# Second residual add moved from the Scalar engine to the Vector engine, with the identity matmul dropped and the Vector schedule rearranged

A Trainium2 kernel in raw Bass, reviewed for correctness before it was run.

## The reference

~~~python
import numpy as np
import jax
import jax.numpy as jnp
def _softmax(x, axis=-1):
    return jax.nn.softmax(x, axis=axis)
def _gelu(x):
    return jax.nn.gelu(x, approximate=True)
def _silu(x):
    return jax.nn.silu(x)
def _sigmoid(x):
    return jax.nn.sigmoid(x)
def _layernorm(x, axis=-1, eps=1e-05):
    m = jnp.mean(x, axis=axis, keepdims=True)
    v = jnp.var(x, axis=axis, keepdims=True)
    return (x - m) / jnp.sqrt(v + eps)
def _scatter_add(tgt, idx, src, axis=0):
    return tgt.at[idx].add(src)
def _segment_sum(src, seg, n):
    return jax.ops.segment_sum(src, seg, n)
kernel_name = 'mk_vit_tower_d1_tok_img256_r4_248e32'
def setup_inputs(seed: int=0):
    np.random.seed(seed)
    _w = jnp.asarray
    def _rec_inputs():
        import jax
        import jax.numpy as jnp
        _rk = jax.random.key(seed)
        x = -0.000125008 + 0.999885 * jax.random.normal(jax.random.fold_in(_rk, 1), (32, 64, 64, 64), jnp.float32)
        return x
    x = _rec_inputs()
    def _L0_tok_setup():
        import jax, jax.numpy as jnp
        import numpy as np
        B, C, H, W = (32, 64, 64, 64)
        STRIDE, HEADS = (4, 8)
        def _ln(x, w, b):
            mu = x.mean(-1, keepdims=True)
            var = ((x - mu) ** 2).mean(-1, keepdims=True)
            return (x - mu) * jax.lax.rsqrt(var + 1e-05) * w + b
        key = jax.random.key(seed)
        ks = jax.random.split(key, 4)
        return {'features': jax.random.normal(ks[0], (B, C, H, W), dtype=jnp.float32), 'ln_q_w': jnp.ones((C,), jnp.float32), 'ln_q_b': jnp.zeros((C,), jnp.float32), 'Wq': jax.random.normal(ks[1], (C, C), dtype=jnp.float32) * 0.02, 'ln_kv_w': jnp.ones((C,), jnp.float32), 'ln_kv_b': jnp.zeros((C,), jnp.float32), 'Wkv': jax.random.normal(ks[2], (2 * C, C), dtype=jnp.float32) * 0.02, 'proj_w': jax.random.normal(ks[3], (C, C), dtype=jnp.float32) * 0.02, 'proj_b': jnp.zeros((C,), jnp.float32), 'conv_stride': STRIDE, 'num_heads': HEADS}
    _L0_tok_all = _L0_tok_setup()
    _L0_tok_in = {k: v for k, v in _L0_tok_all.items() if k in ('ln_q_w', 'ln_q_b', 'Wq', 'ln_kv_w', 'ln_kv_b', 'Wkv', 'proj_w', 'proj_b')}
    del _L0_tok_all
    def _L0_attn_setup():
        import jax, jax.numpy as jnp
        import numpy as np
        from jax import lax
        def _scan_combine(c1, c2):
            a1, b1 = c1
            a2, b2 = c2
            return (a1 * a2, a2 * b1 + b2)
        key = jax.random.key(seed)
        ks = jax.random.split(key, 6)
        B, L, Cin, N, Cout = (4, 1024, 64, 128, 64)
        s = 0.02
        return {'x': jax.random.normal(ks[0], (B, L, Cin), dtype=jnp.float32), 'Wx': jax.random.normal(ks[1], (Cin, N), dtype=jnp.float32) * s, 'bx': jnp.zeros((N,), dtype=jnp.float32), 'Wbc': jax.random.normal(ks[2], (Cin, 2 * N), dtype=jnp.float32) * s, 'bbc': jnp.zeros((2 * N,), dtype=jnp.float32), 'Wd': jax.random.normal(ks[3], (Cin, N), dtype=jnp.float32) * s, 'bd': jnp.zeros((N,), dtype=jnp.float32), 'Wy': jax.random.normal(ks[4], (N, Cout), dtype=jnp.float32) * s, 'by': jnp.zeros((Cout,), dtype=jnp.float32)}
    _L0_attn_all = _L0_attn_setup()
    _L0_attn_in = {k: v for k, v in _L0_attn_all.items() if k in ('Wx', 'bx', 'Wbc', 'bbc', 'Wd', 'bd', 'Wy', 'by')}
    del _L0_attn_all
    def _L0_ffn_setup():
        import jax, jax.numpy as jnp
        import numpy as np
        INPUT_WIDTH = 64
        DEPTH = 7
        OUTPUT_WIDTH = 64
        N_NODES = 2 ** (DEPTH + 1) - 1
        key = jax.random.key(seed)
        k_x, k_w1, k_w2 = jax.random.split(key, 3)
        init1 = 1.0 / np.sqrt(INPUT_WIDTH)
        x = jax.random.normal(k_x, (2, 256, INPUT_WIDTH), dtype=jnp.float32)
        w1s = jax.random.uniform(k_w1, (N_NODES, INPUT_WIDTH), jnp.float32, -init1, init1)
        b1s = jnp.zeros((N_NODES,), jnp.float32)
        w2s = jax.random.uniform(k_w2, (N_NODES, INPUT_WIDTH, OUTPUT_WIDTH), jnp.float32, -init1, init1)
        b2s = jnp.zeros((N_NODES, OUTPUT_WIDTH), jnp.float32)
        return {'x': x, 'w1s': w1s, 'b1s': b1s, 'w2s': w2s, 'b2s': b2s}
    _L0_ffn_all = _L0_ffn_setup()
    _L0_ffn_in = {k: v for k, v in _L0_ffn_all.items() if k in ('w1s', 'b1s', 'w2s', 'b2s')}
    del _L0_ffn_all
    return {'x': x, 'L0_tok_ln_q_w': _L0_tok_in['ln_q_w'], 'L0_tok_ln_q_b': _L0_tok_in['ln_q_b'], 'L0_tok_Wq': _L0_tok_in['Wq'], 'L0_tok_ln_kv_w': _L0_tok_in['ln_kv_w'], 'L0_tok_ln_kv_b': _L0_tok_in['ln_kv_b'], 'L0_tok_Wkv': _L0_tok_in['Wkv'], 'L0_tok_proj_w': _L0_tok_in['proj_w'], 'L0_tok_proj_b': _L0_tok_in['proj_b'], 'L0_attn_Wx': _L0_attn_in['Wx'], 'L0_attn_bx': _L0_attn_in['bx'], 'L0_attn_Wbc': _L0_attn_in['Wbc'], 'L0_attn_bbc': _L0_attn_in['bbc'], 'L0_attn_Wd': _L0_attn_in['Wd'], 'L0_attn_bd': _L0_attn_in['bd'], 'L0_attn_Wy': _L0_attn_in['Wy'], 'L0_attn_by': _L0_attn_in['by'], 'L0_ffn_w1s': _L0_ffn_in['w1s'], 'L0_ffn_b1s': _L0_ffn_in['b1s'], 'L0_ffn_w2s': _L0_ffn_in['w2s'], 'L0_ffn_b2s': _L0_ffn_in['b2s']}
def reference(x, L0_tok_ln_q_w, L0_tok_ln_q_b, L0_tok_Wq, L0_tok_ln_kv_w, L0_tok_ln_kv_b, L0_tok_Wkv, L0_tok_proj_w, L0_tok_proj_b, L0_attn_Wx, L0_attn_bx, L0_attn_Wbc, L0_attn_bbc, L0_attn_Wd, L0_attn_bd, L0_attn_Wy, L0_attn_by, L0_ffn_w1s, L0_ffn_b1s, L0_ffn_w2s, L0_ffn_b2s):
    import jax
    import jax.numpy as jnp
    def _L0_tok_ref(features, ln_q_w, ln_q_b, Wq, ln_kv_w, ln_kv_b, Wkv, proj_w, proj_b, conv_stride, num_heads):
        import jax, jax.numpy as jnp
        import numpy as np
        B, C, H, W = (32, 64, 64, 64)
        STRIDE, HEADS = (4, 8)
        def _ln(x, w, b):
            mu = x.mean(-1, keepdims=True)
            var = ((x - mu) ** 2).mean(-1, keepdims=True)
            return (x - mu) * jax.lax.rsqrt(var + 1e-05) * w + b
        s = conv_stride
        b, c, hh, ww = features.shape
        h, w = (hh // s, ww // s)
        hw, n, d = (h * w, s * s, c // num_heads)
        scale = c ** (-0.5)
        x = features.reshape(b, c, h, s, w, s)
        reduce_feats = x.mean((3, 5)).reshape(b, c, hw).transpose(0, 2, 1)
        unf = x.transpose(0, 1, 2, 4, 3, 5).reshape(b, c, hw, n).transpose(0, 2, 3, 1)
        q = _ln(reduce_feats, ln_q_w, ln_q_b) @ Wq.T
        q = q.reshape(b, hw, num_heads, d).transpose(0, 2, 1, 3)
        kv = _ln(unf, ln_kv_w, ln_kv_b) @ Wkv.T
        kv = kv.reshape(b, hw, n, 2, num_heads, d).transpose(3, 0, 4, 1, 2, 5)
        k, v = (kv[0], kv[1])
        attn = jax.nn.softmax(jnp.einsum('bhpd,bhpnd->bhpn', q * scale, k), axis=-1)
        aggre = jnp.einsum('bhpn,bhpnd->bhpd', attn, v)
        aggre = aggre.transpose(0, 2, 1, 3).reshape(b, hw, c)
        return reduce_feats + aggre @ proj_w.T + proj_b
    def _L0_attn_ref(x, Wx, bx, Wbc, bbc, Wd, bd, Wy, by):
        import jax, jax.numpy as jnp
        import numpy as np
        from jax import lax
        def _scan_combine(c1, c2):
            a1, b1 = c1
            a2, b2 = c2
            return (a1 * a2, a2 * b1 + b2)
        x_proj = x @ Wx + bx
        BC = x @ Wbc + bbc
        delta = x @ Wd + bd
        Bm, C = jnp.split(BC, 2, axis=-1)
        A_bar = jnp.exp(-jax.nn.softplus(delta))
        B_bar = (1.0 - A_bar) * Bm
        u = B_bar * x_proj
        _, h = lax.associative_scan(_scan_combine, (A_bar, u), axis=1)
        y = C * h
        return y @ Wy + by
    def _L0_ffn_ref(x, w1s, b1s, w2s, b2s):
        import jax, jax.numpy as jnp
        import numpy as np
        INPUT_WIDTH = 64
        DEPTH = 7
        OUTPUT_WIDTH = 64
        N_NODES = 2 ** (DEPTH + 1) - 1
        B, S, D = x.shape
        flat_x = x.reshape(B * S, D)
        T = flat_x.shape[0]
        current = jnp.zeros((T,), dtype=jnp.int32)
        all_nodes = []
        all_logits = []
        for _ in range(DEPTH + 1):
            all_nodes.append(current)
            score = jnp.einsum('td,td->t', flat_x, w1s[current]) + b1s[current]
            all_logits.append(score)
            choice = ((jnp.sign(score) + 1.0) / 2.0).astype(jnp.int32)
            current = current * 2 + choice + 1
        logits = jnp.stack(all_logits, axis=1)
        path_weights = jax.nn.gelu(jnp.abs(logits), approximate=False)
        out = jnp.zeros((T, OUTPUT_WIDTH), dtype=x.dtype)
        for i in range(DEPTH + 1):
            nodes_i = all_nodes[i]
            t_i = jnp.einsum('td,tdo->to', flat_x, w2s[nodes_i]) + b2s[nodes_i]
            out = out + t_i * path_weights[:, i][:, None]
        return out.reshape(B, S, OUTPUT_WIDTH)
    h = _L0_tok_ref(x, L0_tok_ln_q_w, L0_tok_ln_q_b, L0_tok_Wq, L0_tok_ln_kv_w, L0_tok_ln_kv_b, L0_tok_Wkv, L0_tok_proj_w, L0_tok_proj_b, 4, 8)
    h = h + _L0_attn_ref(_layernorm(h, axis=-1), L0_attn_Wx, L0_attn_bx, L0_attn_Wbc, L0_attn_bbc, L0_attn_Wd, L0_attn_bd, L0_attn_Wy, L0_attn_by)
    h = h + _L0_ffn_ref(_layernorm(h, axis=-1), L0_ffn_w1s, L0_ffn_b1s, L0_ffn_w2s, L0_ffn_b2s)
    return h
_drawn_inputs = setup_inputs
def setup_inputs(seed=0):
    import zlib
    import numpy as np
    out = dict(_drawn_inputs(seed))
    spreads = {'L0_tok_ln_q_w': (1.0, 0.6),
     'L0_tok_ln_q_b': (0.0, 2.0),
     'L0_tok_ln_kv_w': (1.0, 0.2),
     'L0_tok_ln_kv_b': (0.0, 0.1),
     'L0_tok_proj_b': (0.0, 0.1),
     'L0_attn_bx': (0.0, 0.1),
     'L0_attn_bbc': (0.0, 0.1),
     'L0_attn_bd': (0.0, 0.8),
     'L0_attn_by': (0.0, 0.1),
     'L0_ffn_b1s': (0.0, 0.1),
     'L0_ffn_b2s': (0.0, 0.1)}
    factors = {'L0_attn_Wd': 3.392, 'L0_tok_Wq': 2.701}
    for name, (base, spread) in spreads.items():
        noise = np.random.default_rng([zlib.crc32(name.encode()), seed]).standard_normal(out[name].shape)
        drawn = base * np.exp(spread * noise) if base else spread * noise
        out[name] = jnp.asarray(drawn.astype(out[name].dtype))
    for name, factor in factors.items():
        out[name] = (out[name] * factor).astype(out[name].dtype)
    return out
~~~

## The kernel before

This version passed the check below.

Parts that the change does not touch are left out, as marked.

~~~python
import numpy as np
import concourse.bass as bass
from concourse import mybir
from contextlib import ExitStack
F32 = mybir.dt.float32
F32R = mybir.dt.float32r
ALU = mybir.AluOpType
ACT = mybir.ActivationFunctionType
AX = mybir.AxisListType
P = 128
B, C, HW = 32, 64, 64
S = 4
TH = HW // S
TOK = TH * TH
NP = S * S
HEADS = 8
HD = C // HEADS
PIX = HW * HW
TILES = B // 2
CH = 512
NCH = PIX // CH
ORDER = [0, 4, 2, 6, 1, 5, 3, 7]
EPS = 1e-5
NX = 3
N_ST = 128
DELTA_TOP = 80.0
BF16 = mybir.dt.bfloat16
def front(nc, ctx, banks, x):
# ... lines 29 to 49 left out
    f["proj"] = banks.enter_context(nc.psum_tensor("s_proj", [P, 2, CH], F32))
    for n in ("delta", "ln2"):
        f["bank_" + n] = banks.enter_context(nc.psum_tensor("s_" + n, [P, CH], F32))
    for n in ("zeroed loaded negated parts mask centred2 squared2 var2 ln2 rstd2 norm2 proj_bx proj_c proj_d "
              "below_top exp_delta softplus decayed one_minus gated driven scanned gated_y").split():
        f["is_" + n] = ctx.enter_context(nc.semaphore("r_" + n))
    return f
FRONT_LOADS, ZEROED = 16 * 12, 5
def half(b):
    return slice(C * b, C * b + C)
def tokenizer(nc, ctx, A, h1, avg, cen, x, f):
    def sb(name, shape, dt=F32):
        return ctx.enter_context(nc.sbuf_tensor(name, shape, dt))
    def bank(name):
        return ctx.enter_context(nc.psum_tensor(name, [P, CH], F32))
    def sem(name):
        return ctx.enter_context(nc.semaphore(name))
# ... lines 67 to 100 left out
    b_a = ctx.enter_context(nc.psum_tensor("b_a", [P, 2, CH], F32))
# ... lines 102 to 109 left out
    LOADS, CENTRED, SELECTED, MASKS, FOLDED = 16 * 6, 8, 28, 33, 7
    zeroed, loaded, masks, scaled, prod, folded, x_top, top_pooled = (sem(n) for n in
        ("w_zeroed", "w_loaded", "w_masks", "w_scaled", "w_prod", "w_folded", "x_top", "top_pooled"))
    TOP = PIX // 2
# ... lines 114 to 200 left out
    LO, HI = slice(0, C), slice(C, P)
# ... lines 202 to 209 left out
    def _(sp):
# ... lines 211 to 219 left out
        for b in range(2):
            sp.dma_start(f["w_p"][half(b), :, :], w).then_inc(loaded, 16)
        sp.dma_start(f["b_p"][:, 0:4], A["scan_biases"]).then_inc(loaded, 16)
        for b in range(2):
            sp.dma_start(f["b_p"][half(b), 4:5], A["L0_attn_by"].rearrange("(c o) -> c o", o=1)).then_inc(loaded, 16)
        sp.dma_start(f["w_y"][:, :], A["L0_attn_Wy"]).then_inc(loaded, 16)
        sp.wait_ge(f["is_zeroed"], ZEROED)
        slot_free(sp, TILES - 2)
        for b in range(2):
            sp.dma_start(f["w_d"][half(b), b, :], w[:, 3, :]).then_inc(loaded, 16)
        for b in range(2):
            sp.dma_start(f["b1"][C * b:C * b + 3, 0:NODES], A["b1r"].broadcast_to([3, NODES])).then_inc(loaded, 16)
            sp.dma_start(f["w1"][half(b), 0:NODES], A["w1T"]).then_inc(loaded, 16)
    @block.scalar
    def _(act):
# ... lines 235 to 251 left out
        def pool_bias(t):
            if not live(t):
                return
            act.wait_ge(done["pooled"], t + 1)
            a.activation(h1[:, TOK * t:TOK * t + TOK], rs2[:, 0:TOK], ACT.Identity, scale=1.0 / NP, bias=vec[:, 7:8]).then_inc(done["pooled_biased"], 1)
        def q_mean(t):
            if not live(t):
# ... lines 259 to 263 left out
        def q_ln(t):
            if not live(t):
                return
            act.wait_ge(done["q_var"], t + 1)
            a.activation(rq[:, :], rq[:, :], ACT.Ln, bias=eps[:, :]).then_inc(done["q_ln"], 1)
        def q_rstd(t):
            if not live(t):
# ... lines 271 to 273 left out
        def q_final(t):
# ... lines 275 to 281 left out
            a.activation(q4[:, t % 2, :, :].rearrange("p h (w s) -> p (h w) s", s=S),
                         qs[:, :].rearrange("p (n s) -> p n s", s=1).broadcast_to([P, TOK, S]),
                         ACT.Identity, bias=vec[:, 5:6]).then_inc(done["q_ready"], 1)
        def kv_mean(t):
            if not live(t):
# ... lines 287 to 296 left out
        def kv_ln(t):
            if not live(t):
                return
            act.wait_ge(done["kv_clamped"], t + 1)
            a.activation(rkv[:, :], rkv[:, :], ACT.Ln, bias=eps[:, :]).then_inc(done["kv_ln"], 1)
        def kv_rstd(t):
            if not live(t):
# ... lines 304 to 322 left out
        for i, w in ((0, 0), (1, 2), (2, 2)):
            a.activation(w_sc[:, i, :], w_ld[:, i, :], ACT.Identity, scale=vec[:, w:w + 1]).then_inc(scaled, 1)
        act.wait_ge(x_top, 16)
        act.wait_ge(zeroed, 3)
# ... lines 327 to 354 left out
        act.wait_ge(f["is_var2"], 1)
        a.activation(r2[:, :], b_l2[:, TOK:2 * TOK], ACT.Ln, bias=eps2[:, :]).then_inc(f["is_ln2"], 1)
        act.wait_ge(f["is_ln2"], 1)
        a.activation(r2[:, :], r2[:, :], ACT.Exp, scale=-0.5).then_inc(f["is_rstd2"], 1)
        act.wait_ge(f["is_negated"], 1)
        act.wait_ge(f["is_proj_d"], 1)
        a.activation(mag[:, :], b_d[:, :], ACT.Relu, scale=-1.0, bias=f["top_d"][:, :]).then_inc(f["is_below_top"], 1)
        act.wait_ge(f["is_below_top"], 1)
        a.activation(mag[:, :], mag[:, :], ACT.Exp, scale=-1.0, bias=f["top"][:, :]).then_inc(f["is_exp_delta"], 1)
        act.wait_ge(f["is_exp_delta"], 1)
        a.activation(mag[:, :], mag[:, :], ACT.Ln, bias=1.0).then_inc(f["is_softplus"], 1)
        act.wait_ge(f["is_softplus"], 1)
        a.activation(f["decay"][:, 0, :], mag[:, :], ACT.Exp, scale=-1.0).then_inc(f["is_decayed"], 1)
        act.wait_ge(f["is_centred2"], 2)
        a.activation(sq2[:, :], b_l2[:, 0:TOK], ACT.Square).then_inc(f["is_squared2"], 1)
        act.wait_ge(f["is_decayed"], 1)
        a.activation(f["om"][:, 0, :], f["decay"][:, 0, :], ACT.Identity, scale=-1.0, bias=1.0).then_inc(f["is_one_minus"], 1)
        act.wait_ge(f["is_var2"], 2)
        act.wait_ge(f["is_norm2"], 1)
        a.activation(r2[:, :], b_l2[:, TOK:2 * TOK], ACT.Ln, bias=eps2[:, :]).then_inc(f["is_ln2"], 1)
        act.wait_ge(f["is_ln2"], 2)
        a.activation(r2[:, :], r2[:, :], ACT.Exp, scale=-0.5).then_inc(f["is_rstd2"], 1)
# ... lines 377 to 453 left out
    def _(v):
# ... lines 455 to 570 left out
        def delta_limit():
            v.wait_ge(f["is_loaded"], FRONT_LOADS)
            d.tensor_scalar(f["top_d"][:, :], f["b_p"][:, 3:4], -1.0, DELTA_TOP, ALU.mult, ALU.add).then_inc(f["is_negated"], 1)
        def bias_parts(first):
            b1, rest, part, sel, total, parts = (f[n] for n in "b1 b1_rest b1_part b1_sel b1_sum is_parts".split())
# ... lines 576 to 597 left out
        def scan_first():
            om, decay, drive, states, y, b_p = (f[n] for n in "om decay drive states y b_p".split())
            v.wait_ge(f["is_proj_bx"], 1)
            v.wait_ge(f["is_one_minus"], 1)
            d.scalar_tensor_tensor(two(om[:, 0, :]), b_p2[:, :, 0:TOK], b_p[:, 1:2], two(om[:, 0, :]), ALU.add, ALU.mult).then_inc(f["is_gated"], 1)
            v.wait_ge(f["is_gated"], 1)
            d.scalar_tensor_tensor(two(drive[:, :]), b_p2[:, :, TOK:2 * TOK], b_p[:, 0:1], two(om[:, 0, :]), ALU.add, ALU.mult).then_inc(f["is_driven"], 1)
            v.wait_ge(f["is_driven"], 1)
            v.wait_ge(f["is_decayed"], 1)
# ... lines 607 to 610 left out
            v.wait_ge(f["is_proj_c"], 1)
            d.scalar_tensor_tensor(two(y[:, :]), b_p2[:, :, 0:TOK], b_p[:, 2:3], two(states[:, :]), ALU.add, ALU.mult).then_inc(f["is_gated_y"], 1)
        for t in range(TILES + 4):
            first = t == TILES + 2
# ... lines 615 to 651 left out
    def _(pe):
# ... lines 653 to 742 left out
        def centre_first(i):
            if i > 0:
                pe.wait_ge(f["is_norm2"], i)
            else:
                pe.wait_ge(done["v_copied"], NCH * TILES)
                pe.wait_ge(done["h1_ready"], 3)
            mm(b_l2[:, 0:TOK], cen[:, :], h1[:, TOK * i:TOK * i + TOK], start=True, stop=True).then_inc(f["is_centred2"], 1)
        def variance_first(i):
            pe.wait_ge(f["is_squared2"], i + 1)
# ... lines 752 to 811 left out
NODES = 255
LEVELS = 8
NT = TILES * 4
ROW = 144
UNITS = 12
GRP = 32
BLK = 128
TOKENS = B * TOK
NBLK = (TOKENS + GRP * (BLK - 1)) // BLK
NBLK += -NBLK % 8
X0, P0, H0, ID0 = 0, 64, 76, 140
KT = 7
REG = TOKENS // BLK + 1
SPARE = GRP * REG
CHN, QC = TILES // 2, 8
EARLY_CHUNKS = CHN - 2
EARLY = 16
LATE = NBLK - EARLY
def scan_and_route(nc, ctx, banks, A, h1, avg, cen, f, wt, gid, row0, ident, rows_d):
    def sb(name, shape, dt=F32):
        return ctx.enter_context(nc.sbuf_tensor("r_" + name, shape, dt))
    def sem(name):
        return ctx.enter_context(nc.semaphore("r_" + name))
# ... lines 835 to 856 left out
    def bank(name, n=1):
        return banks.enter_context(nc.psum_tensor("s_" + name, [P, n, CH], F32))
# ... lines 859 to 863 left out
    below_top, exp_delta, softplus, decayed, one_minus, gated, driven, scanned, gated_y = (f["is_" + n] for n in
        "below_top exp_delta softplus decayed one_minus gated driven scanned gated_y".split())
    centred3, squared3, var3, ln3, rstd3, norm3 = (sem(n + "3") for n in "centred squared var ln rstd norm".split())
    y_out, h2_ready = sem("y_out"), sem("h2_ready")
    h_rows, h_kept, x_rows, x_kept, logits, logits_kept = (sem(n) for n in "h_rows h_kept x_rows x_kept logits logits_kept".split())
    chosen, magnitudes, grouped, hot_ready, ranked, ranks_used, rank_hot, slotted, slots_ready, weights, steps, tables_ready = (sem(n) for n in
        "chosen magnitudes grouped hot_ready ranked ranks_used rank_hot slotted slots_ready weights steps tables_ready".split())
    table_part, table_sum = sem("table_part"), sem("table_sum")
    COUNTED, FLOORED, LEADS, ENDED = (1, 5), (2, 6), 7, (4, 10)
    COLUMN, SUMMED, ROWS_READY = (1, 4), (2, 5), (3, 6)
    scattered = [sem(f"scattered{q}") for q in range(2)]
    block = ctx.enter_context(nc.Block(no_gpsimd_drain=True))
    CONST_LN, CONST_ROUTE, CONST_ALL, CONST_TABLE = 2, 9, 13, 21
    COUNT, ENDS, LEAD = (slice(448 + i, 449 + i) for i in range(3))
# ... lines 878 to 881 left out
    def _(sp):
        n = 0
        def ld(dst, src):
            nonlocal n
            sp.dma_start(dst, src).then_inc(table, 16)
            n += 16
        sp.wait_ge(consts, CONST_ALL)
        spare = rows_d[SPARE * BLK:SPARE * BLK + BLK, :]
        sp.dma_start(spare, fill[:, :]).then_inc(filled, 16)
        w2 = A["w2T"]
        for l in range(6):
            k, side = l // 2, l % 2
            n0, cn = 2 ** l - 1, 2 ** l
            if l == 5:
                ld(wt[half(side), :, k, :], w2[:, n0:n0 + cn, :])
                continue
            r = GRP // cn
            for v in range(cn):
                ld(wt[half(side), v * r:(v + 1) * r, k, :], w2[:, n0 + v:n0 + v + 1, :].broadcast_to([C, r, C]))
        for side in range(2):
            ld(wt[half(side), :, 3, :], w2[:, 63:127, :].rearrange("d (g u) o -> d g u o", u=2)[:, :, side, :])
            for m in range(2):
                ld(wt[half(side), :, 4 + m, :], w2[:, 127:255, :].rearrange("d (g u) o -> d g u o", u=4)[:, :, 2 * m + side, :])
        b2 = A["L0_ffn_b2s"]
        for l in range(6):
# ... lines 907 to 923 left out
    def _(pool):
        g = nc.gpsimd
        n = [0]
        def step(ins):
            ins.then_inc(consts, 1)
            n[0] += 1
            pool.wait_ge(consts, n[0])
        step(g.memset(ident[:, :], 0.0))
        step(g.affine_select(out=ident[:, :], in_=ident[:, :], compare_op=ALU.not_equal, fill=1.0, base=0, pattern=[[-1, P]], channel_multiplier=1))
        step(g.memset(hot[:, QC, :], 0.0))
        step(g.iota(group_no[:, :], pattern=[[1, GRP]], base=0, channel_multiplier=0, allow_small_or_imprecise_dtypes=True))
# ... lines 935 to 980 left out
        def scatter(c, k):
# ... lines 982 to 987 left out
            if c < EARLY_CHUNKS - 1:
# ... lines 989 to 994 left out
                if k == 4:
                    pool.wait_ge(h2_ready, 2 * (c + 2) + 2)
                if k == 5:
                    pool.wait_ge(logits_kept, 4 * (c + 2) + 1)
# ... lines 999 to 1009 left out
    def _(act):
# ... lines 1011 to 1019 left out
        def log_var2(c, k):
# ... lines 1021 to 1024 left out
            if i > 0:
                act.wait_ge(norm2, i)
            a.activation(r2[:, :], b_l2[:, TOK:2 * TOK], ACT.Ln, bias=eps[:, :]).then_inc(ln2, 1)
        def recip_std2(c, k):
            if not live(c):
# ... lines 1030 to 1032 left out
        def delta_kept(c, k):
# ... lines 1034 to 1037 left out
            if i > 0:
                act.wait_ge(decayed, i)
            a.activation(mag[:, :], b_d[:, :], ACT.Relu, scale=-1.0, bias=top_d[:, :]).then_inc(below_top, 1)
        def delta_exp(c, k):
            if not live(c):
                return
            act.wait_ge(below_top, 2 * c + k + 1)
            a.activation(mag[:, :], mag[:, :], ACT.Exp, scale=-1.0, bias=top[:, :]).then_inc(exp_delta, 1)
        def soft_plus(c, k):
            if not live(c):
                return
            act.wait_ge(exp_delta, 2 * c + k + 1)
            a.activation(mag[:, :], mag[:, :], ACT.Ln, bias=1.0).then_inc(softplus, 1)
        def decay_exp(c, k):
            if not live(c):
                return
            i = 2 * c + k
            act.wait_ge(softplus, i + 1)
            if i > 1:
                act.wait_ge(scanned, 2 * (i - 1))
            a.activation(decay[:, i % 2, :], mag[:, :], ACT.Exp, scale=-1.0).then_inc(decayed, 1)
        def complement(c, k):
            if not live(c):
                return
            i = 2 * c + k
            act.wait_ge(decayed, i + 1)
            if i > 1:
                act.wait_ge(driven, i - 1)
            a.activation(om[:, i % 2, :], decay[:, i % 2, :], ACT.Identity, scale=-1.0, bias=1.0).then_inc(one_minus, 1)
        def residual(c, k):
            if not live(c):
                return
            i = 2 * c + k
            act.wait_ge(y_out, i + 1)
            if i > 1:
                act.wait_ge(h_rows, i - 1)
                act.wait_ge(centred3, i - 1)
            a.activation(h2[:, i % 2, :], b_p2[:, 0, TOK:2 * TOK], ACT.Identity, bias=b_p[:, 4:5]).then_inc(h2_ready, 1)
        def square3(c, k):
            if not live(c):
                return
            i = 2 * c + k
            act.wait_ge(centred3, i + 1)
            if i > 0:
                act.wait_ge(var3, i)
            a.activation(sq3[:, :], b_l3[:, 0:TOK], ACT.Square).then_inc(squared3, 1)
        def log_var3(c, k):
            if not live(c):
                return
            i = 2 * c + k
            act.wait_ge(var3, i + 1)
            if i > 0:
                act.wait_ge(norm3, i)
            a.activation(r3[:, :], b_l3[:, TOK:2 * TOK], ACT.Ln, bias=eps[:, :]).then_inc(ln3, 1)
        def recip_std3(c, k):
            if not live(c):
                return
            act.wait_ge(ln3, 2 * c + k + 1)
            a.activation(r3[:, :], r3[:, :], ACT.Exp, scale=-0.5).then_inc(rstd3, 1)
        def turned_rows(c, k, at):
            return pay[:, c % 2, 4 * k:4 * k + 4, at:at + C].rearrange("p (b f) c -> p f b c", b=2)
        def keep_h(c, k):
            if not live(c):
                return
            act.wait_ge(h_rows, 2 * c + k + 1)
            if c > 1:
                act.wait_ge(scattered[c % 2], 16 * QC * (c // 2))
# ... lines 1105 to 1115 left out
            act.wait_ge(logits, 2 * c + k + 1)
            if c > 1:
                act.wait_ge(chosen, 14 * (c - 1))
            n = 4 * k + 2 * b
            a.activation(lg[:, c % 2, n:n + 2, :], b_g[:, b, :].rearrange("p (f n) -> p f n", f=2), ACT.Copy).then_inc(logits_kept, 1)
        def path_mags(c):
            if not live(c):
                return
            q = c % 2
            act.wait_ge(chosen, 14 * c + 14)
            if c > 1:
                act.wait_ge(scattered[c % 2], 16 * QC * (c // 2))
                act.wait_ge(weights, 9 * (c - 1))
            a.activation(pay[:, q, :, P0:P0 + 6], lg[:, q, :, 0:6], ACT.Abs).then_inc(magnitudes, 1)
            a.activation(pw[:, q, :, :], lg[:, q, :, 6:8], ACT.Abs).then_inc(magnitudes, 1)
        for t in range(2, CHN + 3):
            recip_std3(t - 3, 1)
            delta_kept(t - 2, 1)
            log_var2(t - 1, 0)
            delta_exp(t - 2, 1)
            recip_std2(t - 1, 0)
            soft_plus(t - 2, 1)
            keep_logits(t - 3, 1, 1)
            keep_logits(t - 3, 1, 0)
            residual(t - 2, 0)
            decay_exp(t - 2, 1)
            complement(t - 2, 1)
            keep_h(t - 3, 0)
            delta_kept(t - 1, 0)
            square3(t - 2, 0)
            keep_x(t - 3, 0)
            square2(t - 1, 1)
            log_var3(t - 2, 0)
            keep_h(t - 3, 1)
            recip_std3(t - 2, 0)
            delta_exp(t - 1, 0)
            soft_plus(t - 1, 0)
            log_var2(t - 1, 1)
            decay_exp(t - 1, 0)
            residual(t - 2, 1)
            recip_std2(t - 1, 1)
            complement(t - 1, 0)
            keep_x(t - 3, 1)
            keep_logits(t - 2, 0, 0)
            square3(t - 2, 1)
            keep_logits(t - 2, 0, 1)
            if t - 3 < CHN - 1:
                path_mags(t - 3)
            square2(t, 0)
            log_var3(t - 2, 1)
        late["path_mags"] = lambda: path_mags(CHN - 1)
    @block.vector
    def _(v):
        d = nc.vector
        two = lambda a: a.rearrange("p (b t) -> p b t", b=2)
        def normalise2(c, k):
            if not live(c):
                return
            i = 2 * c + k
            v.wait_ge(rstd2, i + 1)
            if i > 1:
                v.wait_ge(proj_c, i - 1)
                v.wait_ge(proj_d, i - 1)
            d.tensor_tensor(xn2[:, i % 2, :], b_l2[:, 0:TOK], r2[:, :], ALU.mult).then_inc(norm2, 1)
        def gate(c, k):
# ... lines 1181 to 1184 left out
            v.wait_ge(one_minus, i + 1)
            d.scalar_tensor_tensor(two(om[:, i % 2, :]), b_p2[:, :, 0:TOK], b_p[:, 1:2], two(om[:, i % 2, :]), ALU.add, ALU.mult).then_inc(gated, 1)
        def drive_in(c, k):
            if not live(c):
                return
            i = 2 * c + k
            v.wait_ge(gated, i + 1)
            d.scalar_tensor_tensor(two(drive[:, :]), b_p2[:, :, TOK:2 * TOK], b_p[:, 0:1], two(om[:, i % 2, :]), ALU.add, ALU.mult).then_inc(driven, 1)
        def scan(c, k):
            if not live(c):
                return
            i = 2 * c + k
            v.wait_ge(driven, i + 1)
            v.wait_ge(decayed, i + 1)
            for b in range(2):
                s = slice(TOK * b, TOK * b + TOK)
                d.tensor_tensor_scan(states[:, s], decay[:, i % 2, s], drive[:, s], 0.0, ALU.mult, ALU.add).then_inc(scanned, 1)
        def gate_y(c, k):
            if not live(c):
                return
            i = 2 * c + k
            v.wait_ge(scanned, 2 * i + 2)
            v.wait_ge(proj_c, i + 1)
            if i > 0:
                v.wait_ge(y_out, i)
            d.scalar_tensor_tensor(two(y[:, :]), b_p2[:, :, 0:TOK], b_p[:, 2:3], two(states[:, :]), ALU.add, ALU.mult).then_inc(gated_y, 1)
        def normalise3(c, k):
            if not live(c):
                return
            i = 2 * c + k
            v.wait_ge(rstd3, i + 1)
            if i > 1:
                v.wait_ge(x_rows, i - 1)
                v.wait_ge(logits, i - 1)
            d.tensor_tensor(xn3[:, i % 2, :], b_l3[:, 0:TOK], r3[:, :], ALU.mult).then_inc(norm3, 1)
        def level(c, l):
            q, s = c % 2, 2 ** (LEVELS - 1 - l) - 1
            if l < 5:
                d.tensor_scalar(bits[:, q, l, :], lg[:, q, :, l], 0.0, float(2 ** (4 - l)), ALU.is_gt, ALU.mult).then_inc(chosen, 1)
            else:
                d.tensor_scalar(bits[:, q, l, :], lg[:, q, :, l], 0.0, None, ALU.is_gt).then_inc(chosen, 1)
            v.wait_ge(chosen, 14 * c + 2 * l + 1)
            d.copy_predicated(lg[:, q, :, l + 1:l + 1 + s], bits[:, q, l, :].rearrange("p (n o) -> p n o", o=1).broadcast_to([P, QC, s]).bitcast(U32),
                              lg[:, q, :, l + 1 + s:l + 1 + 2 * s]).then_inc(chosen, 1)
            v.wait_ge(chosen, 14 * c + 2 * l + 2)
        def choose_top(c):
            if not live(c):
                return
            v.wait_ge(logits_kept, 4 * c + 4)
            if c > 1:
                v.wait_ge(weights, 9 * (c - 1))
            level(c, 0)
        def choose_rest(c):
            if not live(c):
                return
            for l in range(1, LEVELS - 1):
                level(c, l)
        def one_hot(c):
            if not live(c):
                return
            q = c % 2
            d.tensor_reduce(grp[:, :], bits[:, q, 0:5, :].rearrange("p l n -> p n l"), AX.X, ALU.add).then_inc(grouped, 1)
            v.wait_ge(grouped, c + 1)
            if c == 0:
                v.wait_ge(consts, CONST_ROUTE)
            else:
                v.wait_ge(ranked, c)
            d.tensor_tensor(hot[:, 0:QC, :], grp[:, :].rearrange("p (n o) -> p n o", o=1).broadcast_to([P, QC, GRP]),
                            group_no[:, :].rearrange("p (o g) -> p o g", o=1).broadcast_to([P, QC, GRP]), ALU.is_equal).then_inc(hot_ready, 1)
        def slots(c):
            if not live(c):
                return
            q = c % 2
            v.wait_ge(ranked, c + 1)
            d.tensor_tensor(rank[:, :, :], b_t[:, 0:QC * GRP].rearrange("p (n g) -> p n g", g=GRP),
                            base[:, q, :].rearrange("p (o g) -> p o g", o=1).broadcast_to([P, QC, GRP]), ALU.add).then_inc(ranks_used, 1)
            d.tensor_tensor(base[:, 1 - q, :], b_t[:, QC * GRP:(QC + 1) * GRP], base[:, q, :], ALU.add).then_inc(ranks_used, 1)
            v.wait_ge(ranks_used, 2 * c + 2)
            d.tensor_tensor(rank[:, :, :], rank[:, :, :], hot[:, 0:QC, :], ALU.mult).then_inc(rank_hot, 1)
            v.wait_ge(rank_hot, c + 1)
            if c > 1:
                v.wait_ge(scattered[c % 2], 16 * QC * (c // 2))
# ... lines 1267 to 1303 left out
        def ends_late():
            v.wait_ge(table_sum, ROWS_READY[0])
            d.tensor_scalar(free_blocks[:, :], blocks[:, :], -1.0, float(REG), ALU.mult, ALU.add).then_inc(table_part, 1)
            v.wait_ge(table_sum, SUMMED[1])
            step(d.tensor_copy(block_end[:, :], b_t[0:GRP, ENDS]))
            d.tensor_scalar(ended[:, :], block_no[:, :], block_end[:, :], None, ALU.is_ge).then_inc(table_part, 1)
            d.tensor_copy(lead_step[:, :], b_t[0:GRP, LEAD]).then_inc(table_part, 1)
        def table_late():
            v.wait_ge(table_sum, ROWS_READY[1])
            d.tensor_scalar(gid[0:1, EARLY:NBLK], b_t[0:1, 0:LATE], float(GRP - 1), None, ALU.min).then_inc(tables_ready, 1)
            step(d.tensor_copy(lead_row[:, :], b_t[0:1, 2 * LATE:3 * LATE]))
            step(d.tensor_tensor(at_block[:, :], b_t[0:1, LATE:2 * LATE], block_no[0:1, :], ALU.add))
            step(d.tensor_scalar(at_block[:, :], at_block[:, :], float(SPARE), None, ALU.min))
            d.scalar_tensor_tensor(row0[0:1, EARLY:NBLK], at_block[:, :], float(BLK), lead_row[:, :], ALU.mult, ALU.add).then_inc(tables_ready, 1)
        normalise2(1, 0)
        gate(0, 1)
        for t in range(2, CHN + 3):
            early = t == EARLY_CHUNKS + 3
            drive_in(t - 2, 1)
            scan(t - 2, 1)
            gate_y(t - 2, 1)
            normalise3(t - 2, 0)
            if early:
                floor_early()
            choose_rest(t - 3)
            normalise2(t - 1, 1)
            gate(t - 1, 0)
            one_hot(t - 3)
            if early:
                ends_early()
            drive_in(t - 1, 0)
            scan(t - 1, 0)
            normalise3(t - 2, 1)
            gate_y(t - 1, 0)
            if t - 3 < CHN - 1:
                slots(t - 3)
            if t - 3 == EARLY_CHUNKS - 1:
                count_rows()
            if early:
                table_early()
            normalise2(t, 0)
            choose_top(t - 2)
            gate(t - 1, 1)
        late["slots"] = lambda: slots(CHN - 1)
        late["count_rows"], late["floor"], late["ends"], late["table"] = count_rows, floor_late, ends_late, table_late
    @block.tensor
    def _(pe):
        mm = nc.tensor.matmul
        def centre2(c, k):
            if not live(c):
                return
            i = 2 * c + k
            if i > 0:
                pe.wait_ge(norm2, i)
            mm(b_l2[:, 0:TOK], cen[:, :], h1[:, TOK * i:TOK * i + TOK], start=True, stop=True).then_inc(centred2, 1)
        def spread2(c, k):
            if not live(c):
                return
            pe.wait_ge(squared2, 2 * c + k + 1)
            mm(b_l2[:, TOK:2 * TOK], avg[:, :], sq2[:, :], start=True, stop=True).then_inc(var2, 1)
        def project_bx(c, k):
            if not live(c):
                return
            i = 2 * c + k
            pe.wait_ge(norm2, i + 1)
            if i > 0:
                pe.wait_ge(h2_ready, i)
            for at, kind in ((0, 1), (TOK, 0)):
                for b in range(2):
                    j = mm(b_p2[:, b, at:at + TOK], w_p[half(b), kind, :], xn2[half(b), i % 2, :], start=True, stop=True)
            j.then_inc(proj_bx, 1)
        def project_c(c, k):
            if not live(c):
                return
            i = 2 * c + k
            pe.wait_ge(driven, i + 1)
            for b in range(2):
                j = mm(b_p2[:, b, 0:TOK], w_p[half(b), 2, :], xn2[half(b), i % 2, :], start=True, stop=True)
            j.then_inc(proj_c, 1)
        def project_d(c, k):
            if not live(c):
                return
            i = 2 * c + k
            pe.wait_ge(norm2, i + 1)
            if i > 0:
                pe.wait_ge(below_top, i)
            for b in range(2):
                j = mm(b_d[:, TOK * b:TOK * b + TOK], w_d[:, b, :], xn2[:, i % 2, :], start=True, stop=True)
            j.then_inc(proj_d, 1)
        def project_y(c, k):
            if not live(c):
                return
            pe.wait_ge(gated_y, 2 * c + k + 1)
            if 2 * c + k == 0:
                pe.wait_ge(consts, CONST_LN)
            i = 2 * c + k
            for b in range(2):
                mm(b_p2[half(b), 0, TOK:2 * TOK], w_y[:, :], y[:, TOK * b:TOK * b + TOK], start=True, stop=False)
            mm(b_p2[:, 0, TOK:2 * TOK], ident[:, :], h1[:, TOK * i:TOK * i + TOK], start=False, stop=True).then_inc(y_out, 1)
        def turn_h(c, k):
            if not live(c):
                return
            i = 2 * c + k
            pe.wait_ge(h2_ready, i + 1)
            if i == 0:
                pe.wait_ge(consts, CONST_LN)
            if k == 1:
                pe.wait_ge(x_kept, i)
            else:
                pe.wait_ge(ranks_used, 2 * c)
            for f in range(2):
                j = nc.tensor.transpose(b_t[:, P * f:P * f + P], h2[:, i % 2, P * f:P * f + P], ident[:, :])
            j.then_inc(h_rows, 1)
        def turn_x(c, k):
            if not live(c):
                return
            i = 2 * c + k
            pe.wait_ge(norm3, i + 1)
            pe.wait_ge(h_kept, i + 1)
            for f in range(2):
                j = nc.tensor.transpose(b_t[:, P * f:P * f + P], xn3[:, i % 2, P * f:P * f + P], ident[:, :])
            j.then_inc(x_rows, 1)
        def centre3(c, k):
            if not live(c):
                return
            i = 2 * c + k
            pe.wait_ge(h2_ready, i + 1)
            if i > 0:
                pe.wait_ge(norm3, i)
            mm(b_l3[:, 0:TOK], cen[:, :], h2[:, i % 2, :], start=True, stop=True).then_inc(centred3, 1)
        def spread3(c, k):
            if not live(c):
# ... lines 1436 to 1438 left out
        def score(c, k):
# ... lines 1440 to 1445 left out
            else:
                pe.wait_ge(parts, 10)
                pe.wait_ge(consts, CONST_ROUTE)
            for f in range(2):
                for b in range(2):
                    mm(b_g[:, b, 256 * f:256 * f + 256], xn3[half(b), i % 2, P * f:P * f + P], w1[half(b), :], start=True, stop=False)
                for b in range(2):
                    j = mm(b_g[:, b, 256 * f:256 * f + 256], one[half(b), :], b1_sum[half(b), :], start=False, stop=True)
            j.then_inc(logits, 1)
        def ranks(c):
# ... lines 1456 to 1460 left out
            n = (QC + 1) * GRP
            mm(b_t[:, 0:n], tri[:, :], flat, start=True, stop=False)
            for s in range(1, QC + 1):
                j = mm(b_t[:, GRP * s:n], one[:, :], flat[:, 0:n - GRP * s], start=False, stop=s == QC)
            j.then_inc(ranked, 1)
        def turn_count(last, bank):
            pe.wait_ge(table_part, COUNTED[last])
            if not last:
                pe.wait_ge(consts, CONST_TABLE)
                pe.wait_ge(below_top, 2 * CHN)
            else:
# ... lines 1472 to 1484 left out
        def rows_late():
            pe.wait_ge(table_part, ENDED[1])
            mm(b_t[0:1, 0:LATE], ones[:, 0:1], ended[:, :], start=True, stop=True)
            mm(b_t[0:1, LATE:2 * LATE], free_blocks[:, :], ended[:, :], start=True, stop=True)
            mm(b_t[0:1, 2 * LATE:3 * LATE], lead_step[:, :], ended[:, :], start=True, stop=False)
            mm(b_t[0:1, 2 * LATE:3 * LATE], lead[0:1, 0:1], ones[0:1, :], start=False, stop=True).then_inc(table_sum, 1)
        spread2(1, 0)
        project_y(0, 0)
# ... lines 1493 to 1526 left out
        late["turn_count"], late["sum"], late["rows"] = lambda: turn_count(1, b_t), sum_late, rows_late
    scan_done = {"b_p2": (h2_ready, 2 * CHN), "b_d": (tables_ready, 2), "b_l2": (norm2, 2 * CHN), "b_g": (logits_kept, 4 * CHN), "b_l3": (norm3, 2 * CHN)}
    return block, (tables_ready, scattered, table, table_loads[0], late, scan_done, (b_p2, b_d, b_l2, b_g, b_l3))
def mix_blocks(nc, ctx, block, routed, wt, gid, row0, ident, rows_d, out_d):
    def sb(name, shape, dt=F32):
        return ctx.enter_context(nc.sbuf_tensor(name, shape, dt))
    def sem(name):
        return ctx.enter_context(nc.semaphore(name))
    ROWS, RING = 16, 4
    PAIRS, TURN = NBLK // 2, ROWS // 2
    TURNS, PEELED = NBLK // ROWS, 2
# ... lines 1538 to 1542 left out
    orow = sb("orow", [P, ROWS, C])
    tables_ready, scattered, table, table_loads, late, scan_done, (b_p2, b_d, b_l2, b_g, b_l3) = routed
    turned = [[b_p2[:, 0, :], b_p2[:, 1, :]], [b_d, b_l2]]
    ob = [b_g[:, i, :] for i in range(2)]
    rb = b_l3
# ... lines 1548 to 1658 left out
    def _(pe):
        mm = nc.tensor.matmul
        def step(k, j):
# ... lines 1662 to 1669 left out
            for h in range(2):
                if there(m):
# ... lines 1672 to 1682 left out
                    pe.wait_ge(weighed, m + 1)
                    nc.tensor.transpose(turned[h][1][:, 2 * P:3 * P], rows[:, i, 16:ROW], ident[:, :]).then_inc(turned_b, 1)
            if there(m - 1):
                i = (2 * j - 2) % RING
# ... lines 1687 to 1695 left out
            if there(m - 2):
                pe.wait_ge(mixed_kept, m - 1)
                if due(m - 2):
                    pe.wait_ge(back_kept, m - 2)
                nc.tensor.transpose(rb[:, 0:P], oT[:, j % 2, :], ident[:, :]).then_inc(back, 1)
        for signal, n in scan_done.values():
            pe.wait_ge(signal, n)
        steps_of(pe, step, 2)
    @block.gpsimd
    def _(pool):
        for b in range(NBLK):
# ... lines 1707 to 1714 left out
            nc.gpsimd.indirect_dma_start(out_d, bass.IndirectOffsetOnAxis(ap=rows[:, i, ID0:ID0 + 1].bitcast(I32), axis=0), orow[:, i, :], None,
                                         bounds_check=TOKENS - 1, oob_is_err=False).then_inc(written[i], 16)
        for i in range(ROWS):
            pool.wait_ge(written[i], 16 * TURNS)
def program(nc, A, out):
    rows_d = nc.dram_tensor("rows_by_group", ((SPARE + 1) * BLK, ROW), F32, kind="Internal").ap()
    with ExitStack() as top:
        h1, avg, cen = (top.enter_context(nc.sbuf_tensor(n, [P, w], F32)) for n, w in (("h1", TILES * TOK), ("avg", P), ("cen", P)))
        x = top.enter_context(nc.sbuf_tensor("x_px", [P, NX, PIX], F32))
# ... lines 1724 to 1727 left out
        wt = top.enter_context(nc.sbuf_tensor("wt", [P, GRP, KT, C], F32))
        gid, row0 = (top.enter_context(nc.sbuf_tensor(n, [1, P], I32)) for n in ("gid", "row0"))
        ident = top.enter_context(nc.sbuf_tensor("ident", [P, P], F32))
        with ExitStack() as ctx:
            block, routed = scan_and_route(nc, ctx, banks, A, h1, avg, cen, f, wt, gid, row0, ident, rows_d)
            mix_blocks(nc, ctx, block, routed, wt, gid, row0, ident, rows_d, out)
            banks.close()
def preorder(node=0, level=0):
    if level == LEVELS - 1:
        return [node]
    return [node] + preorder(2 * node + 1, level + 1) + preorder(2 * node + 2, level + 1)
_INS = ["x", "L0_attn_Wy", "L0_attn_by", "L0_ffn_b2s"]
def kernel(**inputs):
# ... lines 1741 to 1752 left out
    A = {n: nc.dram_tensor("in_" + n, a.shape, mybir.dt.from_np(a.dtype), kind="ExternalInput").ap() for n, a in arrays.items()}
    out = nc.dram_tensor("out", (TOKENS, C), F32, kind="ExternalOutput").ap()
# ... lines 1755 to 1758 left out
~~~

## The change

The residual after the scan was formed in two steps: the PE added `h1` into the output projection through an identity matmul, and ACT then copied the sum out of PSUM with the bias `by`. The new version does both adds in one Vector `scalar_tensor_tensor` that reads the projection from PSUM, the bias column and `h1`. This takes one full matmul per half-chunk off the PE and one activation per half-chunk off ACT. The Vector loop is reordered so that each residual has other Vector work in front of it: level 1 of the tree choice is split out, and the `k = 0` residual comes at the end of the previous trip.

~~~diff
--- before.py
+++ after.py
@@ -1063,17 +1063,8 @@
             act.wait_ge(decayed, i + 1)
             if i > 1:
                 act.wait_ge(driven, i - 1)
             a.activation(om[:, i % 2, :], decay[:, i % 2, :], ACT.Identity, scale=-1.0, bias=1.0).then_inc(one_minus, 1)
-        def residual(c, k):
-            if not live(c):
-                return
-            i = 2 * c + k
-            act.wait_ge(y_out, i + 1)
-            if i > 1:
-                act.wait_ge(h_rows, i - 1)
-                act.wait_ge(centred3, i - 1)
-            a.activation(h2[:, i % 2, :], b_p2[:, 0, TOK:2 * TOK], ACT.Identity, bias=b_p[:, 4:5]).then_inc(h2_ready, 1)
         def square3(c, k):
             if not live(c):
                 return
             i = 2 * c + k
@@ -1136,9 +1127,8 @@
             recip_std2(t - 1, 0)
             soft_plus(t - 2, 1)
             keep_logits(t - 3, 1, 1)
             keep_logits(t - 3, 1, 0)
-            residual(t - 2, 0)
             decay_exp(t - 2, 1)
             complement(t - 2, 1)
             keep_h(t - 3, 0)
             delta_kept(t - 1, 0)
@@ -1151,9 +1141,8 @@
             delta_exp(t - 1, 0)
             soft_plus(t - 1, 0)
             log_var2(t - 1, 1)
             decay_exp(t - 1, 0)
-            residual(t - 2, 1)
             recip_std2(t - 1, 1)
             complement(t - 1, 0)
             keep_x(t - 3, 1)
             keep_logits(t - 2, 0, 0)
@@ -1207,8 +1196,17 @@
             v.wait_ge(proj_c, i + 1)
             if i > 0:
                 v.wait_ge(y_out, i)
             d.scalar_tensor_tensor(two(y[:, :]), b_p2[:, :, 0:TOK], b_p[:, 2:3], two(states[:, :]), ALU.add, ALU.mult).then_inc(gated_y, 1)
+        def residual(c, k):
+            if not live(c):
+                return
+            i = 2 * c + k
+            v.wait_ge(y_out, i + 1)
+            if i > 1:
+                v.wait_ge(h_rows, i - 1)
+                v.wait_ge(centred3, i - 1)
+            d.scalar_tensor_tensor(h2[:, i % 2, :], b_p2[:, 0, TOK:2 * TOK], b_p[:, 4:5], h1[:, TOK * i:TOK * i + TOK], ALU.add, ALU.add).then_inc(h2_ready, 1)
         def normalise3(c, k):
             if not live(c):
                 return
             i = 2 * c + k
@@ -1236,10 +1234,14 @@
             level(c, 0)
         def choose_rest(c):
             if not live(c):
                 return
-            for l in range(1, LEVELS - 1):
+            for l in range(2, LEVELS - 1):
                 level(c, l)
+        def choose_second(c):
+            if not live(c):
+                return
+            level(c, 1)
         def one_hot(c):
             if not live(c):
                 return
             q = c % 2
@@ -1324,8 +1326,10 @@
             gate_y(t - 2, 1)
             normalise3(t - 2, 0)
             if early:
                 floor_early()
+            choose_second(t - 3)
+            residual(t - 2, 1)
             choose_rest(t - 3)
             normalise2(t - 1, 1)
             gate(t - 1, 0)
             one_hot(t - 3)
@@ -1341,8 +1345,9 @@
                 count_rows()
             if early:
                 table_early()
             normalise2(t, 0)
+            residual(t - 1, 0)
             choose_top(t - 2)
             gate(t - 1, 1)
         late["slots"] = lambda: slots(CHN - 1)
         late["count_rows"], late["floor"], late["ends"], late["table"] = count_rows, floor_late, ends_late, table_late
@@ -1393,14 +1398,11 @@
         def project_y(c, k):
             if not live(c):
                 return
             pe.wait_ge(gated_y, 2 * c + k + 1)
-            if 2 * c + k == 0:
-                pe.wait_ge(consts, CONST_LN)
-            i = 2 * c + k
             for b in range(2):
-                mm(b_p2[half(b), 0, TOK:2 * TOK], w_y[:, :], y[:, TOK * b:TOK * b + TOK], start=True, stop=False)
-            mm(b_p2[:, 0, TOK:2 * TOK], ident[:, :], h1[:, TOK * i:TOK * i + TOK], start=False, stop=True).then_inc(y_out, 1)
+                j = mm(b_p2[half(b), 0, TOK:2 * TOK], w_y[:, :], y[:, TOK * b:TOK * b + TOK], start=True, stop=True)
+            j.then_inc(y_out, 1)
         def turn_h(c, k):
             if not live(c):
                 return
             i = 2 * c + k
~~~

## The check

The check is the build for the chip, then a run in the instruction-level simulator with its race detector on. The run must end, and the outputs must be finite and agree with the reference within bounds. The ways it can end:

A. it passes
B. a data race: two accesses to the same memory (SBUF, PSUM or DRAM) that nothing orders, a PSUM bank conflict among them
C. a semaphore race: a wait that different increments can meet, or an increment or clear that is not ordered with a wait and can change what the wait sees
D. deadlock or hang: instructions wait on each other for ever, whether the build finds the cycle, the simulator stops, or the run times out
E. NaN or inf turns up in an output or on the way
F. wrong values: finite, but they differ from the reference by more than the check allows
G. a read of memory that was never written or still holds another tile's data, or an access out of bounds
H. the build refuses the kernel: no space, an operand or instruction that the hardware rules do not allow, or a check of the builder such as low-precision accumulation
I. the chip stops the program with an error

## The review, before the run

**Calls of `residual` over all trips (highest risk).** `TILES` is 16, so `CHN = 8` and there are 16 half-chunks, `i = 2c + k`. Each must raise `h2_ready` once.

The old ACT loop ran `for t in range(2, CHN + 3)` with `residual(t - 2, 0)` and `residual(t - 2, 1)`. Taking `live(c)` as `0 <= c < CHN`, both cover `c = 0..7`, giving 16 increments.

The new Vector loop has the same range but calls `residual(t - 2, 1)` and `residual(t - 1, 0)`. The first covers `c = 0..7`, 8 calls. The second starts at `t = 2` with `c = 1`, so it covers `c = 1..7`, 7 calls. The total is 15, and `residual(0, 0)` is never issued.

A call that is skewed one trip earlier needs a copy in the prologue. The Vector prologue is still only `normalise2(1, 0)` and `gate(0, 1)`. The hunk offsets leave no room for an undisplayed edit there. `scan_first` in the tokenizer stops at `is_gated_y`, and `h2_ready` is created inside `scan_and_route`, so the earlier block cannot raise it.

**What waits on the missing increment.**
- PE, `project_bx(0, 1)`: `if i > 0: pe.wait_ge(h2_ready, i)` needs 1.
- PE, `centre3(0, 0)` and `turn_h(0, 0)`: `pe.wait_ge(h2_ready, i + 1)` needs 1.
- `scan_done["b_p2"] = (h2_ready, 2 * CHN)` needs 16, and only 15 can ever arrive.

**Can the Vector engine reach its first `residual`, (0, 1)?** At `t = 2` it comes after `normalise3(0, 0)`, which waits `rstd3 >= 1`. That chain runs through `ln3`, `var3`, `squared3` and `centred3`, and ends at `centre3(0, 0)` waiting `h2_ready >= 1`. Vector therefore waits for PE and ACT while PE waits for Vector.

It probably stops sooner. `gate(0, 1)` reads the `b_p2` columns that `project_bx(0, 1)` writes, and that matmul itself needs `h2_ready >= 1`. Part of the wait in `gate` is not shown, but `scan_first` waits on `is_proj_bx` at the same place. `residual(0, 1)` also needs `y_out >= 2`, which lies behind the same projection. Nothing outside the cycle raises `h2_ready`.

**Old version for comparison.** ACT issued `residual(0, 0)` in its first trip with only `y_out >= 1` as its gate. `project_y(0, 0)` in the PE prologue supplied that, so the chain could start.

**Checked and found safe.**
- `project_y`: the two matmuls write partition halves 0-63 and 64-127 of one bank. Per the Trainium skill's PSUM page, a start clears bits only in the quadrants it writes, so `start=True, stop=True` on each is sound. `j.then_inc(y_out, 1)` sits on the later matmul, and matmuls complete in order.
- The dropped `consts` wait guarded only `ident`; `turn_h` keeps its own.
- Arithmetic: `(b_p2 + b_p[:, 4:5]) + h1` equals the old sum. The shapes are all `[P, TOK]`. There is one PSUM tensor input and one SBUF tensor input, both from partition 0.
- Reuse of `h2`: the waits `h_rows >= i - 1` and `centred3 >= i - 1` are carried over for the two slots.
- `b_p2` columns 256-511 of bank 0: reuse is guarded by the `h2_ready` wait in `project_bx`.
- `chosen`: level 0, then level 1, then levels 2 to 6 still give 14 increments per chunk in the same order.
- Later `residual(c, 0)` calls come after `gate_y(c, 0)` in Vector order, so steady state alone would not hang.

**Place of least trust:** `residual(t - 1, 0)` in a loop that starts at `t = 2`, with no `residual(0, 0)` before it. The little that runs before the stop contains no new unordered access, so a race report first is unlikely.

A 2%, B 2%, C 1%, D 92%, E 0%, F 1%, G 1%, H 1%, I 0%.

Forecast: D

## The result

The version deadlocked.

~~~text
DeadlockException: Deadlock detected!
simulate(): machine quiescent with 50 timeline(s) still parked — deadlock:
  core 0 I-4698: parked on SemWait { wait: SyncWait { sync_type: semaphore, id: 194, ant_name: Some("r_magnitudes"), wait_mode: sem_ge_imm, wait_value: Some(2), wait_reg: None }, receive_overhead_ns: 35 }
  core 0 I-4699: parked on DeviceAcquire { device: Engine { engine: Pool, component: WAIT_STAGE }, role: OTHER, parts: DeviceParts { mask: 65535, mode: 0 } }
  core 0 I-4700: parked on DeviceAcquire { device: Engine { engine: Pool, component: WAIT_STAGE }, role: OTHER, parts: DeviceParts { mask: 65535, mode: 0 } }
  core 0 I-4702: parked on DeviceAcquire { device: Engine { engine: Pool, component: WAIT_STAGE }, role: OTHER, parts: DeviceParts { mask: 65535, mode: 0 } }
  core 0 I-4703: parked on DeviceAcquire { device: Engine { engine: Pool, component: WAIT_STAGE }, role: OTHER, parts: DeviceParts { mask: 65535, mode: 0 } }
  core 0 I-4704: parked on DeviceAcquire { device: Engine { engine: Pool, component: WAIT_STAGE }, role: OTHER, parts: DeviceParts { mask: 65535, mode: 0 } }
  core 0 I-4706: parked on DeviceAcquire { device: Engine { engine: Pool, component: WAIT_STAGE }, role: OTHER, parts: DeviceParts { mask: 65535, mode: 0 } }
  core 0 I-4707: parked on DeviceAcquire { device: Engine { engine: Pool, component: WAIT_STAGE }, role: OTHER, parts: DeviceParts { mask: 65535, mode: 0 } }
  core 0 I-4709: parked on DeviceAcquire { device: Engine { engine: Pool, component: WAIT_STAGE }, role: OTHER, parts: DeviceParts { mask: 65535, mode: 0 } }
  core 0 I-5083: parked on SemWait { wait: SyncWait { sync_type: semaphore, id: 179, ant_name: Some("r_centred3"), wait_mode: sem_ge_imm, wait_value: Some(1), wait_reg: None }, receive_overhead_ns: 8 }
  core 0 I-5085: parked on DeviceAcquire { device: Engine { engine: Activation, component: WAIT_STAGE }, role: OTHER, parts: DeviceParts { mask: 65535, mode: 0 } }
  core 0 I-5705: parked on SemWait { wait: SyncWait { sync_type: semaphore, id: 111, ant_name: Some("r_proj_bx"), wait_mode: sem_ge_imm, wait_value: Some(2), wait_reg: None }, receive_overhead_ns: 11 }
  core 0 I-6442: parked on DeviceAcquire { device: Engine { engine: PE, component: WAIT_STAGE }, role: OTHER, parts: DeviceParts { mask: 65535, mode: 0 } }
  core 0 I-6442: parked on SemWait { wait: SyncWait { sync_type: semaphore, id: 186, ant_name: Some("r_h2_ready"), wait_mode: sem_ge_imm, wait_value: Some(1), wait_reg: None }, receive_overhead_ns: 29 }
[cut]
~~~

## The repair

A later version passed the same check. Against the failing version:

~~~diff
--- before.py
+++ after.py
@@ -1312,18 +1312,19 @@
             d.tensor_copy(lead_step[:, :], b_t[0:GRP, LEAD]).then_inc(table_part, 1)
         def table_late():
             v.wait_ge(table_sum, ROWS_READY[1])
             d.tensor_scalar(gid[0:1, EARLY:NBLK], b_t[0:1, 0:LATE], float(GRP - 1), None, ALU.min).then_inc(tables_ready, 1)
             step(d.tensor_copy(lead_row[:, :], b_t[0:1, 2 * LATE:3 * LATE]))
             step(d.tensor_tensor(at_block[:, :], b_t[0:1, LATE:2 * LATE], block_no[0:1, :], ALU.add))
             step(d.tensor_scalar(at_block[:, :], at_block[:, :], float(SPARE), None, ALU.min))
             d.scalar_tensor_tensor(row0[0:1, EARLY:NBLK], at_block[:, :], float(BLK), lead_row[:, :], ALU.mult, ALU.add).then_inc(tables_ready, 1)
         normalise2(1, 0)
+        residual(0, 0)
         gate(0, 1)
         for t in range(2, CHN + 3):
             early = t == EARLY_CHUNKS + 3
             drive_in(t - 2, 1)
             scan(t - 2, 1)
             gate_y(t - 2, 1)
             normalise3(t - 2, 0)
             if early:
                 floor_early()
~~~

## Why

**The fault.** `h2_ready` must rise once per half-chunk, 16 times (`CHN = 8`, two halves). The old ACT loop, `for t in range(2, CHN + 3)`, called `residual(t - 2, 0)` and `residual(t - 2, 1)`. Both reach `c = 0..7`.

The new Vector loop has the same range but calls `residual(t - 2, 1)` and `residual(t - 1, 0)`. At `t = 2` the second call has `c = 1`, so it reaches only `c = 1..7`. Nothing in the Vector prologue, which holds `normalise2(1, 0)` and `gate(0, 1)`, makes up for it. `residual(0, 0)` is never issued, and at most 15 increments exist.

**How the machine stops.** In Vector's order, `gate(0, 1)` stands in the prologue, before every `residual` call. The first of those is `residual(0, 1)` in the trip `t = 2`.

- PE is parked on `r_h2_ready` at value 1. Three calls in the code shown ask for that value: `project_bx(0, 1)` through `if i > 0: pe.wait_ge(h2_ready, i)`, and `centre3(0, 0)` and `turn_h(0, 0)` through `i + 1`. None can run, whichever PE meets first.
- Vector is parked on `r_proj_bx` at value 2 (I-5705). No residual has run, so `h2_ready` is 0. Value 2 fits `gate(0, 1)`, which has `i = 1`; its exact wait line is left out above. `project_bx(0, 1)` would supply it, and that matmul itself needs `h2_ready >= 1`.
- ACT is parked on `r_centred3` at value 1, which is `square3(0, 0)`. It needs `centre3(0, 0)`.
- Pool waits for `r_magnitudes` at value 2. In the code shown, `path_mags` on ACT is what raises it, and ACT issues its first live call at `t = 3`, behind the stalled `square3(0, 0)`. Pool is a follower.

The cycle is therefore between PE and Vector. PE waits for an increment that Vector issues only after `gate(0, 1)`, and `gate(0, 1)` waits for a projection that PE holds back until that increment. `residual(0, 1)` could not open the cycle even without `gate`: it needs `y_out >= 2`, which lies behind the same projection.

**The repair.** Its one added line, `residual(0, 0)`, stands between `normalise2(1, 0)` and `gate(0, 1)`.

- Its only wait is `y_out >= 1`, since `i = 0` skips the other two. PE's prologue supplies that with `project_y(0, 0)`, which needs `gated_y >= 1` from `scan_first`.
- The failing run shows that Vector got past `normalise2(1, 0)`, so the line is reachable.
- The position matters: placed after `gate(0, 1)`, the call would stay behind the same wait (not run).

With it, both halves cover `c = 0..7`. The count reaches the 16 that `scan_done` asks for with `(h2_ready, 2 * CHN)`. This is a cure: it restores missing work, namely the first half-chunk of `h2`, and does not loosen any wait.

The repair leaves the rest of the change alone: the merged `project_y`, the dropped identity matmul, the Vector arithmetic, and the split of level 1 into `choose_second`. They pass with the added line, so they did not cause the stop.

**Not settled.** PE's trip order is left out, so which of the three `h2_ready >= 1` waits I-6442 is cannot be told. The tool output is cut, so other parked entries are not known.

## On a chip

It would hang a chip too, because the waits are real semaphore waits and each instruction that could satisfy one of them is itself stuck behind another. This rests on the code, and on the Trainium skill's page "Debugging Trainium Hangs", which lists an unsatisfiable set of semaphore waits as a cause of kernel hangs; it was not run on a chip.

## The review in hindsight

The review was right in letter and cause. The step that decided it was listing the values of `c` for each call against `for t in range(2, CHN + 3)`: "it covers `c = 1..7`, 7 calls. The total is 15, and `residual(0, 0)` is never issued." It then looked for a prologue copy and found only `normalise2(1, 0)` and `gate(0, 1)`; the repair adds exactly that copy.

It first followed Vector as far as `normalise3(0, 0)` and then said it "probably stops sooner" at `gate(0, 1)`. The wait on `r_proj_bx` at 2 bears out the second, although the wait line of `gate` is left out above. Reading the prologue first would have put the earlier stop in front. The conclusion does not depend on it, so there is no real flaw.

The review also cleared the merged `project_y`, the dropped `consts` wait and the steady state. The passing run with one added line agrees.

## What to carry to other kernels

When a call in a software-pipelined loop is moved to another engine or shifted by a trip, list the arguments that each call takes over the whole range and count its increments against the largest wait. Where the loop starts at the trip in which a sibling's `t - 2` is the first item, a call with an argument of `t - 1` skips that item unless a prologue issues it. Place that prologue call ahead of any wait on the same engine that depends on its increment: here `residual(0, 0)` stands before `gate(0, 1)`.
